# A change to a kernel

A Trainium2 kernel in Tile. Each change is traced through the code before it is run; then its result is given, and at the end why.

## The inputs

The reference program's inputs, by name, type and shape:

~~~text
x: float32 [4096, 512]
adj: int32 [4096, 4096]
L0_gnn_WQ: float32 [512, 512]
L0_gnn_WK: float32 [512, 512]
L0_gnn_WV: float32 [512, 512]
L0_gnn_we: float32 [1, 64]
L0_gnn_be: float32 [1]
L1_gnn_W_self: float32 [512, 512]
L1_gnn_b_self: float32 [512]
L1_gnn_W_nb: float32 [512, 512]
L1_gnn_b_nb: float32 [512]
L1_gnn_W_comb: float32 [1024, 512]
L1_gnn_b_comb: float32 [512]
~~~

## The kernel

This version passes the check below. Parts that the changes do not touch are left out, as marked.

~~~python
from contextlib import ExitStack
import concourse.bass as bass
import concourse.tile as tile
from concourse import mybir
from concourse.bass import ds, ts
from concourse.masks import make_identity
from concourse._compat import with_exitstack
F32 = mybir.dt.float32
BF16 = mybir.dt.bfloat16
I32 = mybir.dt.int32
AF = mybir.ActivationFunctionType
ALU = mybir.AluOpType
AX = mybir.AxisListType
PSUM = bass.MemoryType.PSUM
DRAM = bass.MemoryType.DRAM
P = 128
D = 512
NC = D // P
H = 8
HD = D // H
EPS = 1e-5
NEG = -1.0e30
FLOOR = -1.0e29
TIE = -(2.0**-25)
def layernorm(nc, pool, x, xn, n):
    st = pool.tile([P, n, 6], F32, tag="ln_st", name="ln_st")
    mv = pool.tile([P, n, 2], F32, tag="ln_mv", name="ln_mv")
# ... lines 28 to 30 left out
    v = pool.tile([P, n], F32, tag="ln_v", name="ln_v")
    nc.vector.tensor_scalar(v, mv[:, :, 1], EPS, None, ALU.add)
    s = pool.tile([P, n], F32, tag="ln_s", name="ln_s")
    nc.scalar.activation(s, v, AF.Sqrt)
    r = pool.tile([P, n], F32, tag="ln_r", name="ln_r")
    nc.vector.reciprocal(r, s)
    c = pool.tile([P, n], F32, tag="ln_c", name="ln_c")
# ... lines 38 to 45 left out
def split3(nc, pool, src, d1, d2, d3, shape):
    nc.scalar.copy(d1, src)
    r = pool.tile(shape, F32, tag="split_r", name="split_r")
    nc.vector.tensor_tensor(r, src, d1, ALU.subtract)
    nc.scalar.copy(d2, r)
    nc.vector.tensor_tensor(d3, r, d2, ALU.subtract)
# ... lines 52 to 69 left out
):
    nc = tc.nc
    N = x.shape[0]
    KT = N // P
    TB = 4
    NB = KT // TB
    CH = 512
    NCH = N // CH
    HALF = N // 2
    G8 = 8
    NG = KT // G8
    GPH = NG // 2
    QCH = 1024
    dram = ctx.enter_context(tc.tile_pool(name="dram", bufs=1, space=DRAM))
    qT_d = dram.tile([2, KT, P, 2, P], F32, tag="qT_d", name="qT_d")
    kT_d = dram.tile([2, P, N], F32, tag="kT_d", name="kT_d")
    vS_d = dram.tile([P, KT, 4, 3, HD], BF16, tag="vS_d", name="vS_d")
    mT_d = dram.tile([KT, P, KT, P], BF16, tag="mT_d", name="mT_d")
    x1_d = dram.tile([N, D], F32, tag="x1_d", name="x1_d")
    cpool = ctx.enter_context(tc.tile_pool(name="const", bufs=1))
    ident = cpool.tile([P, P], F32, tag="ident", name="ident")
    make_identity(nc, ident)
    identb = cpool.tile([P, P], BF16, tag="identb", name="identb")
    nc.vector.tensor_copy(identb, ident)
    deg = cpool.tile([P, KT, N // QCH], F32, tag="deg", name="deg")
    with ExitStack() as l0:
        rpool = l0.enter_context(tc.tile_pool(name="resident", bufs=1))
        kT = rpool.tile([P, 2, N], F32, tag="kT", name="kT")
        vS = rpool.tile([P, KT, 4, 3, HD], BF16, tag="vS", name="vS")
        e_all = rpool.tile([P, KT, H], F32, tag="e_all", name="e_all")
        with ExitStack() as pa:
            wp = pa.enter_context(tc.tile_pool(name="w", bufs=1))
            ap = pa.enter_context(tc.tile_pool(name="a", bufs=2))
            pst = pa.enter_context(tc.tile_pool(name="pst", bufs=2, space=PSUM))
            psm = pa.enter_context(tc.tile_pool(name="psm", bufs=4, space=PSUM))
            pse = pa.enter_context(tc.tile_pool(name="pse", bufs=1, space=PSUM))
            def load_x(b):
                xt = ap.tile([P, TB, D], F32, tag="xt", name="xt")
                nc.sync.dma_start(
                    xt, x[ds(b * TB * P, TB * P), :].rearrange("(t p) f -> p t f", p=P)
                )
                return xt
            nxt = load_x(0)
            ws = []
            for name, w in (("wq", wqT), ("wk", wkT), ("wv", wvT)):
                t = wp.tile([P, NC, D], F32, tag=name, name=name)
# ... lines 116 to 118 left out
            web = wp.tile([P, 2], F32, tag="web", name="web")
# ... lines 120 to 124 left out
            beb = wp.tile([P, 1], F32, tag="beb", name="beb")
            nc.gpsimd.dma_start(beb, be.rearrange("(o d) -> o d", o=1).to_broadcast([P, 1]))
            for b in range(NB):
# ... lines 128 to 130 left out
                xn = ap.tile([P, TB, D], F32, tag="xn", name="xn")
                layernorm(nc, ap, xt, xn, TB)
                hT = ap.tile([P, NC, TB * P], F32, tag="hT", name="hT")
                for t in range(TB):
                    pt = pst.tile([P, NC, P], F32, tag="pt", name="pt")
# ... lines 136 to 138 left out
                qst = ap.tile([P, NC, TB * P], F32, tag="qst", name="qst")
                kst = ap.tile([P, 2, TB * P], F32, tag="kst", name="kst")
                for w_s, isq in ((wq_s, True), (wk_s, False)):
                    for e in range(NC):
                        pm = psm.tile([P, TB * P], F32, tag="pm", name="pm")
# ... lines 144 to 165 left out
                vst = ap.tile([P, TB, 4, 3, HD], BF16, tag="vst", name="vst")
                for t in range(TB):
                    pm = psm.tile([P, H, HD], F32, tag="pm", name="pv")
# ... lines 169 to 183 left out
                    pe = pse.tile([P, H], F32, tag="pe", name="pe")
# ... lines 185 to 196 left out
        with ExitStack() as pb:
            bp = pb.enter_context(tc.tile_pool(name="b", bufs=2))
            b3 = pb.enter_context(tc.tile_pool(name="b3", bufs=3))
            ps_s = pb.enter_context(tc.tile_pool(name="ps_s", bufs=2, space=PSUM))
            ps_t = pb.enter_context(tc.tile_pool(name="ps_t", bufs=2, space=PSUM))
            ps_a = pb.enter_context(tc.tile_pool(name="ps_a", bufs=2, space=PSUM))
            def load_tile(g, qt):
                qT = bp.tile([P, 2, P], F32, tag="qT", name="qT")
                nc.sync.dma_start(qT, qT_d[g, qt])
                xg = bp.tile([P, 2 * P], F32, tag="xg", name="xg")
                nc.sync.dma_start(xg, x[ts(qt, P), ts(g, 2 * P)])
                am = bp.tile([P, N], BF16, tag="am", name="am")
                for j in range(N // QCH):
                    at = b3.tile([P, QCH], I32, tag="adj", name="adj")
# ... lines 211 to 215 left out
            def mask_out(qt, am):
                for j in range(N // QCH):
                    mk = bp.tile([P, QCH], BF16, tag="mk", name="mk")
# ... lines 219 to 222 left out
                    pt = ps_t.tile([P, G8, P], BF16, tag="pt", name="ptm")
                    for i in range(G8):
                        nc.tensor.transpose(pt[:, i, :], mk[:, ts(i, P)], identb)
                    mT = bp.tile([P, G8, P], BF16, tag="mT", name="mT")
                    nc.scalar.copy(mT, pt)
                    nc.gpsimd.dma_start(mT_d[qt, :, ts(j, G8), :], mT)
            def compare(u, s, hf):
                S, m = u["S"][s], u["m"][s]
                hd = b3.tile([P, HALF], BF16, tag="hd", name="hd")
                nc.vector.tensor_scalar(
                    hd, S[:, ts(hf, HALF)], m[:, 1:2], TIE, ALU.subtract, ALU.is_ge
                )
                u["hd"][s, hf] = hd
            def scores(u, j):
                g, qt, pr = u["at"]
                for s in range(2):
                    pss = ps_s.tile([P, CH], F32, tag=f"ps{s}", name=f"ps{s}")
# ... lines 240 to 269 left out
            def transposed(u, k):
                s, gi = divmod(k, NG)
                hd = u["hd"][s, gi // GPH]
                pt = ps_t.tile([P, G8, P], BF16, tag="pt", name="pt")
                for i in range(G8):
                    nc.tensor.transpose(
                        pt[:, i, :], hd[:, ts((gi % GPH) * G8 + i, P)], identb
                    )
                hT = b3.tile([P, G8, P], BF16, tag="hdT", name="hdT")
                if k % 2 == 0:
                    nc.scalar.copy(hT, pt)
                else:
                    nc.vector.tensor_copy(hT, pt)
                return hT
            def values(u, k, hT):
                g, qt, pr = u["at"]
                s, gi = divmod(k, NG)
                if gi == 0:
                    u["av"] = ps_a.tile([P, 3 * HD], F32, tag="av", name="av")
# ... lines 289 to 297 left out
                if gi == NG - 1:
# ... lines 299 to 304 left out
                    if pr == 1 and s == 1:
                        xo = bp.tile([P, 2 * P], F32, tag="xo", name="xo")
# ... lines 307 to 313 left out
            NK = 2 * NG
            for ti in range(len(tiles) + 1):
                for pr in range(2):
                    u = None
                    if ti < len(tiles):
                        g, qt = tiles[ti]
                        if pr == 0:
                            qT, xg, am = loaded
                            o = bp.tile([P, 2 * P], F32, tag="o", name="o")
                        if g == 1 and qt == 0:
                            nc.sync.dma_start(kT[:, pr, :], kT_d[pr])
                        u = {
                            "at": (g, qt, pr), "qT": qT, "xg": xg, "am": am, "o": o,
                            "S": [b3.tile([P, N], F32, tag="S", name="S") for _ in range(2)],
                            "m": [b3.tile([P, 2], F32, tag=f"m{s}", name=f"m{s}") for s in range(2)],
# ... lines 329 to 333 left out
                    for j in range(max(NCH, NK)):
                        if u is not None and j < NCH:
                            scores(u, j)
                        if prev is not None and j < NK:
                            if j == GPH - 1:
                                compare(prev, 1, 0)
# ... lines 340 to 344 left out
                            hT = h1
                        if u is not None and j == NCH // 2 - 1:
                            rowmax(u, 0)
                    if prev is not None:
                        values(prev, NK - 1, hT)
                        pg, pqt, ppr = prev["at"]
                        if (pg, pqt) == (0, KT - 1):
                            nc.sync.dma_start(
                                vS[:, :, 2 * ppr : 2 * ppr + 2], vS_d[:, :, 2 * ppr : 2 * ppr + 2]
                            )
                    if u is not None:
                        rowmax(u, 1)
                        compare(u, 0, 0)
                        compare(u, 0, 1)
                        if pr == 0:
                            if g == 0:
                                mask_out(qt, am)
                        if pr == 0 and ti + 1 < len(tiles):
                            loaded = load_tile(*tiles[ti + 1])
                    prev = u
    with ExitStack() as l1:
        rp = l1.enter_context(tc.tile_pool(name="l1res", bufs=1))
        rdeg = rp.tile([P, KT], F32, tag="rdeg", name="rdeg")
# ... lines 368 to 370 left out
        Gs = rp.tile([P, KT, 3, D], BF16, tag="Gs", name="Gs")
        R = rp.tile([P, KT, D], F32, tag="R", name="R")
        with ExitStack() as pf:
            fp = pf.enter_context(tc.tile_pool(name="fold", bufs=1))
            pst = pf.enter_context(tc.tile_pool(name="pst1", bufs=2, space=PSUM))
            psm = pf.enter_context(tc.tile_pool(name="psm1", bufs=4, space=PSUM))
            wS = fp.tile([P, NC, D], F32, tag="wS", name="wS")
            wN = fp.tile([P, NC, D], F32, tag="wN", name="wN")
            bb = fp.tile([P, D], F32, tag="bb", name="bb")
            nc.sync.dma_start(bb, bcomb.rearrange("(o d) -> o d", o=1).to_broadcast([P, D]))
            with tc.tile_pool(name="foldtmp", bufs=1) as ft:
                for k, (wT, bias, dst) in enumerate(((wselfT, bself, wS), (wnbT, bnb, wN))):
                    wt = ft.tile([P, NC, D], F32, tag="wt", name="wt")
                    nc.sync.dma_start(wt, wT.rearrange("(c p) f -> p c f", p=P))
                    wc = ft.tile([P, NC, D], F32, tag="wc", name="wc")
                    nc.sync.dma_start(wc, wcomb[ts(k, D), :].rearrange("(c p) f -> p c f", p=P))
                    bc = ft.tile([P, NC], F32, tag="bc", name="bc")
                    nc.sync.dma_start(bc, bias.rearrange("(c p) -> p c", p=P))
                    bw = ft.tile([P, NC, P], F32, tag="bw", name="bw")
                    for c in range(NC):
                        nc.vector.tensor_copy(bw[:, c, :], bc[:, c : c + 1].to_broadcast([P, P]))
                    for i in range(NC):
                        pm = psm.tile([P, D], F32, tag="pm", name="pmw")
                        for c in range(NC):
# ... lines 395 to 397 left out
                            )
                        nc.scalar.copy(dst[:, i, :], pm)
                    pm = psm.tile([P, D], F32, tag="pm", name="pmb")
                    for c in range(NC):
# ... lines 402 to 405 left out
            fq = pf.enter_context(tc.tile_pool(name="f2", bufs=2))
            for qt in range(KT):
                xt = fq.tile([P, 1, D], F32, tag="xt", name="xt1")
                nc.sync.dma_start(xt[:, 0, :], x1_d[ts(qt, P), :])
                xn = fq.tile([P, 1, D], F32, tag="xn", name="xn1")
                layernorm(nc, fq, xt, xn, 1)
                pt = pst.tile([P, NC, P], F32, tag="pt", name="pt1")
                for c in range(NC):
                    nc.tensor.transpose(pt[:, c, :], xn[:, 0, ts(c, P)], ident)
                hT = fq.tile([P, NC, P], F32, tag="hT", name="hT1")
                nc.scalar.activation(hT, pt, AF.Relu)
                pg = psm.tile([P, D], F32, tag="pm", name="pg")
                pr_ = psm.tile([P, D], F32, tag="pm", name="pr")
                for dst, w in ((pg, wN), (pr_, wS)):
                    for c in range(NC):
                        nc.tensor.matmul(
                            dst, hT[:, c, :], w[:, c, :], start=(c == 0), stop=(c == NC - 1)
                        )
                split3(nc, fq, pg, Gs[:, qt, 0, :], Gs[:, qt, 1, :], Gs[:, qt, 2, :], [P, D])
                nc.vector.tensor_tensor(R[:, qt, :], pr_, bb, ALU.add)
        with ExitStack() as pc:
            cp = pc.enter_context(tc.tile_pool(name="c", bufs=3))
            psc = pc.enter_context(tc.tile_pool(name="psc", bufs=2, space=PSUM))
            for qt in range(KT):
                mT = cp.tile([P, KT, P], BF16, tag="mT1", name="mT1")
                nc.sync.dma_start(mT, mT_d[qt])
                x1 = cp.tile([P, D], F32, tag="x1", name="x1")
                nc.sync.dma_start(x1, x1_d[ts(qt, P), :])
                pa_ = psc.tile([P, D], F32, tag="agg", name="agg")
                for kt in range(KT):
                    for t in range(3):
                        nc.tensor.matmul(
                            pa_, mT[:, kt, :], Gs[:, kt, t, :],
                            start=(kt == 0 and t == 0), stop=(kt == KT - 1 and t == 2),
                        )
                y = cp.tile([P, D], F32, tag="y", name="y")
                nc.vector.scalar_tensor_tensor(
                    y, pa_, rdeg[:, qt : qt + 1], R[:, qt, :], ALU.mult, ALU.add
                )
                nc.vector.scalar_tensor_tensor(y, y, 0.0, x1, ALU.max, ALU.add)
                nc.gpsimd.dma_start(out[ts(qt, P), :], y)
SEG = 256
NPL = 4096 // SEG
LIST = 24
LEV = 4
BINS = 32
META = 64
M_PEN = LIST
M_DEG = 2 * LIST
M_LN = M_DEG + 1
M_RD = M_LN + 2
ROW = D + META
M_X = ROW
ROWX = ROW + D
CAPS = (24, 15, 14, 13, 12, 12, 12, 11, 11, 11, 10, 10, 10, 10, 9, 9,
        9, 9, 9, 8, 8, 8, 8, 8, 7, 7, 7, 7, 6, 6, 6, 5)
GRP = 4
GMAX = 6
DENSE = 8
MAGIC = 0x5F3759DF
def stats_of(nc, pool, x, mv):
    st = pool.tile([P, 6], F32, tag="st_s", name="st_s")
    nc.vector.bn_stats(st, x)
    nc.vector.bn_aggr(mv, st)
def newton(nc, pool, v, r, n, steps):
    c = pool.tile([P, n], F32, tag="nw_c", name="nw_c")
    for _ in range(steps):
        nc.vector.tensor_tensor(c, r, r, ALU.mult)
        nc.vector.tensor_tensor(c, c, v, ALU.mult)
        nc.vector.tensor_scalar(c, c, -0.5, 1.5, ALU.mult, ALU.add)
        nc.vector.tensor_tensor(r, r, c, ALU.mult)
# ... lines 477 to 479 left out
):
    nc = tc.nc
    N = x.shape[0]
    KT = N // P
    TB = 2
    NB = KT // TB
    dram = ctx.enter_context(tc.tile_pool(name="sdram", bufs=1, space=DRAM))
    K_d = dram.tile([N + P, ROWX], F32, tag="K_d", name="K_d")
    V_d = dram.tile([N * H, HD], F32, tag="V_d", name="V_d")
    G_d = dram.tile([N + P, D], F32, tag="G_d", name="G_d")
    W_d = dram.tile([N, SEG], F32, tag="W_d", name="W_d")
    X1_d = dram.tile([N, D], F32, tag="X1_d", name="X1_d")
    cp = ctx.enter_context(tc.tile_pool(name="sconst", bufs=1))
    ident = cp.tile([P, P], F32, tag="sid", name="sid")
    make_identity(nc, ident)
    identb = cp.tile([P, P], BF16, tag="sidb", name="sidb")
    nc.vector.tensor_copy(identb, ident)
    beb = cp.tile([P, 1], F32, tag="sbe", name="sbe")
    nc.gpsimd.dma_start(beb, be.rearrange("(o d) -> o d", o=1).to_broadcast([P, 1]))
    hio = cp.tile([P, H], F32, tag="hio", name="hio")
    nc.gpsimd.iota(hio, [[1, H]], base=0, channel_multiplier=0, allow_small_or_imprecise_dtypes=True)
    ones = cp.tile([P, P], F32, tag="s1", name="s1")
    nc.vector.memset(ones, 1.0)
    flags = cp.tile([P, KT], F32, tag="flags", name="flags")
    nc.vector.memset(flags, 0.0)
    nfl = [0]
    def flag_col():
        nfl[0] += 1
        return flags[:, nfl[0] - 1 : nfl[0]]
    perm = cp.tile([P, KT], I32, tag="perm", name="perm")
    sidx = cp.tile([P, KT, LIST], I32, tag="sidx", name="sidx")
    smeta = cp.tile([P, KT, 8], F32, tag="smeta", name="smeta")
    cnts = cp.tile([P, KT], F32, tag="cnts", name="cnts")
    wN = cp.tile([P, NC, D], F32, tag="swN", name="swN")
    bb = cp.tile([P, D], F32, tag="sbb", name="sbb")
    wp = ctx.enter_context(tc.tile_pool(name="sw", bufs=1))
    hT = wp.tile([P, KT, NC, P], F32, tag="hT_R", name="hTall")
    ws = {}
    def load_w(name, w, tag):
        t = wp.tile([P, NC, D], F32, tag=tag, name=name)
        nc.sync.dma_start(t, w.rearrange("(c p) f -> p c f", p=P))
        ws[name] = t
    V_w = V_d.rearrange("(n h) d -> n (h d)", h=H)
    def project(dst, h, w):
        for c in range(NC):
            nc.tensor.matmul(dst, h[:, c, :], w[:, c, :], start=(c == 0), stop=(c == NC - 1))
    def values(t, ps, pool, eng):
        pv = ps.tile([P, D], F32, tag="pm", name="pv")
        project(pv, hT[:, t], ws["wv"])
        vs = pool.tile([P, D], F32, tag="gs", name="vs")
        nc.scalar.activation(vs, pv, AF.Copy, scale=1.0 / H)
        eng.dma_start(V_w[ts(t, P), :], vs)
    EARLY_V = 22
    with ExitStack() as pa:
        lp = pa.enter_context(tc.tile_pool(name="sl", bufs=1))
        li = pa.enter_context(ExitStack())
        ap = li.enter_context(tc.tile_pool(name="sa", bufs=2))
        a3 = li.enter_context(tc.tile_pool(name="sa3", bufs=3))
        pst = pa.enter_context(tc.tile_pool(name="spst", bufs=2, space=PSUM))
        psm = pa.enter_context(tc.tile_pool(name="spsm", bufs=3, space=PSUM))
        psw = pa.enter_context(tc.tile_pool(name="spsw", bufs=2, space=PSUM))
        XB = 4
        def load_x(b):
            xt = ap.tile([P, XB, D], F32, tag="xt", name="xt")
            nc.sync.dma_start(
                xt, x[ds(b * XB * P, XB * P), :].rearrange("(t p) f -> p t f", p=P)
            )
            return xt
        def load_adj(t):
            halves = []
            for j in range(2):
                at = a3.tile([P, N // 2], I32, tag="adjt", name="adjt")
                nc.sync.dma_start(at, adj[ts(t, P), ts(j, N // 2)])
                halves.append(at)
            j, c = divmod(t * P, N // 2)
            blk = halves[j][:, c : c + P]
# ... lines 556 to 558 left out
            )
            return halves
        nxt = load_x(0)
        load_w("wk", wkT, "w_a")
        zero = lp.tile([P, D], F32, tag="s0", name="s0")
        nc.vector.memset(zero, 0.0)
        for c in range(0, ROWX, D):
            w = min(D, ROWX - c)
            nc.gpsimd.dma_start(K_d[N : N + P, c : c + w], zero[:, 0:w])
        nc.gpsimd.dma_start(G_d[N : N + P, :], zero)
        web = lp.tile([P, H, HD], F32, tag="swe", name="swe")
        for h in range(H):
            nc.gpsimd.dma_start(web[:, h, :], we.to_broadcast([P, HD]))
        planes = lp.tile([P, NPL, P], BF16, tag="planes", name="planes")
        for s in range(NPL):
            nc.gpsimd.tensor_scalar(planes[:, s, :], ident, float(2 ** (s + 8)), None, ALU.mult)
        jrow = lp.tile([P, SEG], BF16, tag="jrow", name="jrow")
        nc.gpsimd.iota(jrow, [[1, SEG]], base=0, channel_multiplier=0, allow_small_or_imprecise_dtypes=True)
        tri = lp.tile([P, P], BF16, tag="tri", name="tri")
# ... lines 578 to 582 left out
        onesb = lp.tile([P, P], BF16, tag="onesb", name="onesb")
        nc.vector.memset(onesb, 1.0)
        binv = lp.tile([P, BINS, KT], F32, tag="binv", name="binv")
# ... lines 586 to 589 left out
        pio = lp.tile([P, P], F32, tag="pio", name="pio")
        nc.gpsimd.iota(pio, [[1, P]], base=0, channel_multiplier=0, allow_small_or_imprecise_dtypes=True)
        pcol = lp.tile([P, 1], F32, tag="pcol", name="pcol")
        nc.gpsimd.iota(pcol, [[0, 1]], base=0, channel_multiplier=1, allow_small_or_imprecise_dtypes=True)
        sgb = lp.tile([P, 1], F32, tag="sgb", name="sgb")
        nc.vector.memset(sgb, -200.0)
        dg = lp.tile([P, KT], I32, tag="dg", name="dg")
        nc.gpsimd.dma_start(
            dg, bass.AP(tensor=adj.tensor, offset=adj.offset, ap=[[N + 1, P], [P * (N + 1), KT]])
        )
        selfs = lp.tile([P, KT], F32, tag="selfs", name="selfs")
        nc.gpsimd.tensor_scalar(selfs, dg, 0.0, None, ALU.is_gt)
        slot0 = lp.tile([P, KT], F32, tag="slot0", name="slot0")
# ... lines 603 to 607 left out
        top = lp.tile([P, KT, LIST], F32, tag="top", name="top")
        meta = lp.tile([P, KT, META], F32, tag="meta", name="meta")
        nc.gpsimd.memset(meta, 0.0)
        deg = meta[:, :, M_DEG]
        def words(t, at):
            pw = psw.tile([P, SEG], F32, tag="pw", name="pw")
            nc.tensor.matmul(pw, identb, jrow, start=True, stop=False)
            for j in range(2):
                mk = ap.tile([P, N // 2], BF16, tag="mkt", name="mkt")
# ... lines 617 to 619 left out
                for i in range(NPL // 2):
# ... lines 621 to 624 left out
                    )
            return pw
        def top24(dst, src, w1, w2):
            nc.vector.max(dst[:, 0:8], src)
            nc.vector.match_replace(w1, dst[:, 0:8], src, 0.0)
            nc.vector.max(dst[:, 8:16], w1)
            nc.vector.match_replace(w2, dst[:, 8:16], w1, 0.0)
            nc.vector.max(dst[:, 16:24], w2)
        def words_top(t, pw):
            ww = ap.tile([P, SEG], F32, tag="ww", name="ww")
            nc.scalar.copy(ww, pw)
            nc.gpsimd.dma_start(W_d[ts(t, P), :], ww)
            w1 = ap.tile([P, SEG], F32, tag="w1", name="w1")
            w2 = ap.tile([P, SEG], F32, tag="w2", name="w2")
            top24(top[:, t, :], pw, w1, w2)
        BATCHES = (0, 10, 20, 28, KT)
        NBM = 10
        def decode(t0, n):
            W = n * LIST
            src = top[:, t0 : t0 + n, :].rearrange("p t l -> p (t l)")
            nc.vector.tensor_reduce(flag_col(), top[:, t0 : t0 + n, LIST - 1], AX.X, ALU.max)
            wi = lp.tile([P, NBM * LIST], I32, tag="d_wi", name="d_wi")[:, :W]
            nc.vector.tensor_copy(wi, src)
            ji = lp.tile([P, NBM * LIST], I32, tag="d_ji", name="d_ji")[:, :W]
            nc.vector.tensor_scalar(ji, wi, SEG - 1, None, ALU.bitwise_and)
            jf = lp.tile([P, NBM * LIST], F32, tag="d_jf", name="d_jf")[:, :W]
            nc.vector.tensor_scalar(jf, ji, float(1 - 127 * SEG), None, ALU.add)
            nc.vector.tensor_scalar(wi, wi, 8, None, ALU.logical_shift_right)
            wf = lp.tile([P, NBM * LIST], F32, tag="d_wf", name="d_wf")[:, :W]
            nc.vector.tensor_copy(wf, wi)
            cand = lp.tile([P, NBM, LEV, LIST], F32, tag="d_cand", name="d_cand")[:, :n]
            eb = lp.tile([P, NBM * LIST], I32, tag="d_eb", name="d_eb")[:, :W]
            pb = lp.tile([P, NBM * LIST], I32, tag="d_pb", name="d_pb")[:, :W]
# ... lines 658 to 670 left out
            lf = lp.tile([P, NBM, LIST], F32, tag="d_lf", name="d_lf")[:, :n]
            w1 = lp.tile([P, LEV * LIST], F32, tag="d_w1", name="d_w1")
            w2 = lp.tile([P, LEV * LIST], F32, tag="d_w2", name="d_w2")
# ... lines 674 to 680 left out
            z = lp.tile([P, NBM, LIST], F32, tag="d_z", name="d_z")[:, :n]
# ... lines 682 to 702 left out
        for t in range(KT):
            b, i = divmod(t, XB)
            if i == 0:
# ... lines 706 to 708 left out
                mv = ap.tile([P, XB, 2], F32, tag="mv", name="mv")
                for k in range(XB):
                    stats_of(nc, ap, xt[:, k, :], mv[:, k, :])
                v = ap.tile([P, XB], F32, tag="rs_v", name="rs_v")
                nc.vector.tensor_scalar(v, mv[:, :, 1], EPS, None, ALU.add)
                g = ap.tile([P, XB], I32, tag="rs_h", name="rs_h")
                nc.vector.tensor_scalar(g, v.bitcast(I32), 1, None, ALU.logical_shift_right)
                rs = ap.tile([P, XB], F32, tag="rs_r", name="rs_r")
# ... lines 717 to 725 left out
            hn = ap.tile([P, D], F32, tag="hn", name="hn")
# ... lines 727 to 730 left out
            pw = words(t, at)
            if pend is not None:
                words_top(*pend)
                if pend[0] + 1 in BATCHES:
# ... lines 735 to 737 left out
            pt = pst.tile([P, NC, P], F32, tag="pt", name="pt")
            for c in range(NC):
                nc.tensor.transpose(pt[:, c, :], hn[:, ts(c, P)], ident)
            nc.scalar.copy(hT[:, t], pt)
            pk = psm.tile([P, D], F32, tag="pm", name="pk")
            project(pk, hT[:, t], ws["wk"])
            ks = ap.tile([P, D], F32, tag="ks", name="ks")
# ... lines 745 to 758 left out
        fo = pa.enter_context(tc.tile_pool(name="sfo", bufs=2))
        late_v = list(range(EARLY_V, KT))
        def more_values(n):
            for t in late_v[:n]:
                values(t, psm, fo, nc.gpsimd)
            del late_v[:n]
        more_values(4)
        rk = pa.enter_context(tc.tile_pool(name="srk", bufs=1))
        degc = rk.tile([P, KT], F32, tag="degc", name="degc")
        nc.vector.tensor_scalar(degc, deg, float(BINS - 1), None, ALU.min)
        oh = rk.tile([P, BINS, KT], BF16, tag="r_oh", name="r_oh")
# ... lines 770 to 772 left out
        tot = rk.tile([P, BINS * KT], F32, tag="r_tot", name="r_tot")
        acc = rk.tile([P, BINS * KT], F32, tag="r_acc", name="r_acc")
        ohf = oh.rearrange("p b t -> p (b t)")
        HF = BINS * KT // 2
        for k in range(2):
            p_t = psm.tile([P, HF], F32, tag="pm", name="r_pt")
            nc.tensor.matmul(p_t, onesb, ohf[:, ts(k, HF)], start=True, stop=True)
            nc.scalar.copy(tot[:, ts(k, HF)], p_t)
        more_values(2)
        one = binv.rearrange("p b t -> p (b t)")
# ... lines 783 to 785 left out
        for k in range(2):
            p_p = psm.tile([P, HF], F32, tag="pm", name="r_pp")
# ... lines 788 to 794 left out
        rank = rk.tile([P, KT], I32, tag="rank", name="rank")
        nc.vector.tensor_copy(rank, degc)
        ri = rk.tile([P, 2, KT], I32, tag="r_i", name="r_i")
        nc.vector.tensor_scalar(ri[:, 0, :], rank, P - 1, None, ALU.bitwise_and)
        nc.vector.tensor_scalar(ri[:, 1, :], rank, 7, None, ALU.logical_shift_right)
        rf = rk.tile([P, 2, KT], F32, tag="r_f", name="r_f")
        nc.vector.tensor_copy(rf, ri)
        ohr = rk.tile([P, KT, KT], F32, tag="r_ohr", name="r_ohr")
# ... lines 803 to 806 left out
        tk = rk.tile([P, KT, 2, KT], BF16, tag="r_tk", name="r_tk")
# ... lines 808 to 811 left out
        ohp = rk.tile([P, KT, P], BF16, tag="r_ohp", name="r_ohp")
# ... lines 813 to 816 left out
        pp = psm.tile([P, 2, KT], F32, tag="pm", name="r_pm")
# ... lines 818 to 821 left out
        p0 = rk.tile([P, KT], F32, tag="r_p0", name="r_p0")
        nc.vector.tensor_copy(p0, pp[:, 0, :])
        nc.vector.scalar_tensor_tensor(perm, pp[:, 1, :], float(P), p0, ALU.mult, ALU.add)
    with ExitStack() as pb:
        bp = pb.enter_context(tc.tile_pool(name="sb", bufs=2))
        xp = pb.enter_context(tc.tile_pool(name="sbx", bufs=8))
        gp = pb.enter_context(tc.tile_pool(name="sg", bufs=4))
        psq = pb.enter_context(tc.tile_pool(name="spsq", bufs=2, space=PSUM))
        pst = pb.enter_context(tc.tile_pool(name="spst2", bufs=2, space=PSUM))
        psm = pb.enter_context(tc.tile_pool(name="spsm2", bufs=4, space=PSUM))
        pb.enter_context(tc.manual_schedule())
        def gather(dst, src, idx):
            nc.gpsimd.indirect_dma_start(
                out=dst, out_offset=None, in_=src,
                in_offset=bass.IndirectOffsetOnAxis(ap=idx, axis=0),
            )
        def transposed(src):
            pt = pst.tile([P, NC, P], F32, tag="tr", name="tr")
            for c in range(NC):
                nc.tensor.transpose(pt[:, c, :], src[:, ts(c, P)], ident)
            return pt
        st = [dict() for _ in range(KT)]
        def rows(r):
            km = xp.tile([P, ROWX], F32, tag="km", name="km", bufs=8)
            gather(km, K_d[:, :], perm[:, r : r + 1])
            st[r].update(km=km, xg=km[:, M_X:ROWX])
        def lists(r):
            nc.vector.tensor_copy(sidx[:, r, :], st[r]["km"][:, D : D + LIST])
        def query_norm(r):
            s = st[r]
            nc.scalar.copy(smeta[:, r, :], s["km"][:, D + M_DEG : D + M_DEG + 8])
            s["hq"] = bp.tile([P, D], F32, tag="hn", name="hq")
            nc.scalar.activation(
                s["hq"], s["xg"], AF.Relu, bias=smeta[:, r, M_LN + 1 - M_DEG : M_LN + 2 - M_DEG],
                scale=smeta[:, r, M_LN - M_DEG : M_LN + 1 - M_DEG],
            )
        def query_turn(r):
            st[r]["hqp"] = transposed(st[r]["hq"])
        def query_copy(r):
            s = st[r]
            s["hqT"] = bp.tile([P, NC, P], F32, tag="hqT", name="hqT")
            nc.scalar.copy(s["hqT"], s["hqp"])
        def query(r):
            s = st[r]
            s["q"] = psq.tile([P, D], F32, tag="q", name="q")
            project(s["q"], s["hqT"], ws["wq"])
        def key_gathers(r):
            S = CAPS[r]
            tiles = [(st[r]["km"][:, 0:D].unsqueeze(1), 0, 1)]
            todo = []
            for g0 in range(1, S, GRP):
                g = min(GRP, S - g0)
                kg = gp.tile([P, GRP, D], F32, tag="kg", name="kg")
                for i in range(g):
                    todo.append((kg[:, i, :], K_d[:, :], sidx[:, r, g0 + i : g0 + i + 1]))
                tiles.append((kg[:, :g, :], g0, g))
            st[r]["kg"] = tiles
            return todo
        def value_gathers(r):
            s = st[r]
            s["o"] = xp.tile([P, D], F32, tag="o", name="o", bufs=2)
            return [(s["o"][:, ts(h, HD)], V_d[:, :], s["vi"][:, h : h + 1]) for h in range(H)]
        def scores(r):
            s = st[r]
            sc = bp.tile([P, LIST, H], F32, tag="sc", name="sc")
            for kk, g0, g in s["kg"]:
                pr = bp.tile([P, GRP, D], F32, tag="pr", name="pr", bufs=1)
# ... lines 889 to 891 left out
                nc.vector.tensor_reduce(
                    sc[:, g0 : g0 + g, :],
                    pr[:, :g, :].rearrange("p g (h d) -> p g h d", h=H), AX.X, ALU.add,
                )
            s["sc"] = sc
        def winners(r):
            s = st[r]
            S = CAPS[r]
            sc = s["sc"]
# ... lines 901 to 906 left out
            m = bp.tile([P, H], F32, tag="m", name="m")
# ... lines 908 to 920 left out
            win = bp.tile([P, H], F32, tag="win", name="win")
# ... lines 922 to 925 left out
            vi = xp.tile([P, H], I32, tag="vi", name="vi")
            nc.vector.tensor_tensor(vi, win, hio, ALU.add)
            s["vi"] = vi
        def layer1_stats(r):
            s = st[r]
            xo = xp.tile([P, D], F32, tag="xo", name="xo", bufs=2)
            nc.vector.tensor_tensor(xo, s["xg"], s["o"], ALU.add)
            nc.sync.dma_start(X1_d[ts(r, P), :], xo)
            mv = bp.tile([P, 2], F32, tag="mv1", name="mv1")
            stats_of(nc, bp, xo, mv)
            v = bp.tile([P, 1], F32, tag="v1", name="v1")
            nc.vector.tensor_scalar(v, mv[:, 1:2], EPS, None, ALU.add)
            rs = bp.tile([P, 1], F32, tag="rs1", name="rs1")
            nc.scalar.activation(rs, v, AF.Sqrt)
            s.update(xo=xo, mv=mv, v=v, rs=rs)
        def layer1_norm(r):
            s = st[r]
            xo, mv, v, rs = (s[k] for k in ("xo", "mv", "v", "rs"))
            nc.vector.reciprocal(rs, rs)
            newton(nc, bp, v, rs, 1, 1)
            nb = bp.tile([P, 1], F32, tag="nb1", name="nb1")
            nc.vector.scalar_tensor_tensor(nb, mv[:, 0:1], -1.0, rs, ALU.mult, ALU.mult)
            hn = bp.tile([P, D], F32, tag="hn1", name="hn1")
            nc.scalar.activation(hn, xo, AF.Relu, bias=nb, scale=rs)
            s["hn"] = hn
        def layer1_turn(r):
            st[r]["hnp"] = transposed(st[r]["hn"])
        def layer1_copy(r):
            s = st[r]
            s["hT1"] = bp.tile([P, NC, P], F32, tag="hT1", name="hT1")
            nc.scalar.copy(s["hT1"], s["hnp"])
        def layer1(r):
            s = st[r]
            for k, w in (("pg", wN), ("pr", wS)):
                s[k] = psm.tile([P, D], F32, tag="pm", name=k)
                project(s[k], s["hT1"], w)
        def layer1_move(r):
            s = st[r]
            s["gs"] = bp.tile([P, D], F32, tag="gs", name="gs")
            nc.scalar.copy(s["gs"], s["pg"])
        def layer1_out(r):
            s = st[r]
            own = bp.tile([P, D], F32, tag="own", name="own", bufs=1)
            nc.vector.scalar_tensor_tensor(
                own, s["pg"], smeta[:, r, M_RD + 1 - M_DEG : M_RD + 2 - M_DEG], bb,
                ALU.mult, ALU.add,
            )
            nc.vector.tensor_tensor(R[:, r, :], s["pr"], own, ALU.add)
        def scatter(r):
            nc.gpsimd.indirect_dma_start(
                out=G_d[:, :], out_offset=bass.IndirectOffsetOnAxis(ap=perm[:, r : r + 1], axis=0),
                in_=st[r]["gs"], in_offset=None,
            )
            st[r] = None
        nc.sync.dma_start(bb, bcomb.rearrange("(o d) -> o d", o=1).to_broadcast([P, D]))
        F = wp.tile([P, 4 * NC + 2, D], F32, tag="hT_R", name="sF")
        for k, (wT, bias) in enumerate(((wselfT, bself), (wnbT, bnb))):
# ... lines 983 to 987 left out
            bc = cp.tile([P, NC], F32, tag=f"bc{k}", name="bc")
# ... lines 989 to 993 left out
        wS = wp.tile([P, NC, D], F32, tag="w_b", name="swS")
        folded = [None, None]
        def fold(k):
            folded[k] = []
            wc = F[:, ds((2 * k + 1) * NC, NC), :]
            for i in range(NC):
                pm = psm.tile([P, D], F32, tag="pm", name="pmw")
                project(pm, F[:, ds(2 * k * NC, NC), ts(i, P)], wc)
                folded[k].append(pm)
        def fold_copy(k):
            for i, pm in enumerate(folded[k]):
                nc.scalar.copy((wS, wN)[k][:, i, :], pm)
            folded[k] = psm.tile([P, D], F32, tag="pm", name="pmb")
            project(
                folded[k], F[:, 4 * NC + k, :].rearrange("p (c q) -> p c q", q=P),
                F[:, ds((2 * k + 1) * NC, NC), :],
            )
        def fold_bias(k):
            nc.vector.tensor_tensor(bb, folded[k], bb, ALU.add)
# ... lines 1013 to 1016 left out
        def dense_words():
            wg = bp.tile([P, DENSE, SEG], F32, tag="pr", name="wg", bufs=1)
            for r in range(DENSE):
                gather(wg[:, r, :], W_d[:, :], perm[:, r : r + 1])
            return wg
        def dense_turn(wg):
            wT = wp.tile([P, 2, DENSE, P], I32, tag="w_a", name="wT")
            for a in range(0, DENSE, 2):
                pt = pst.tile([P, NC, P], F32, tag="tr", name="tr")
                for h in range(2):
                    for b in range(2):
                        nc.tensor.transpose(pt[:, 2 * h + b, :], wg[:, a + b, ts(h, P)], ident)
                nc.vector.tensor_copy(
                    wT[:, :, a : a + 2, :], pt.rearrange("p (h b) q -> p h b q", h=2)
                )
            return wT
        def on(step, r):
            if 0 <= r < KT:
                return step(r)
            return []
        for i in range(-5, KT + 8):
            if i == 5:
                R = wp.tile([P, KT, D], F32, tag="hT_R", name="sR")
            a, b = on(key_gathers, i), on(value_gathers, i - 2)
            while a or b:
                for q, n in ((a, max(1, round(len(a) / max(1, len(b))))), (b, 1)):
                    for g in q[:n]:
                        gather(*g)
                    del q[:n]
            on(rows, i + 5)
            if i == KT:
                wg = dense_words()
            on(query_copy, i + 2)
            on(layer1_copy, i - 5)
            on(layer1_move, i - 7)
            on(layer1_stats, i - 3)
            on(query_norm, i + 4)
            on(query, i + 1)
            on(layer1, i - 6)
            if i == KT + 2:
                wT = dense_turn(wg)
            for step, k in between.get(i, ()):
                step(k)
            on(scores, i)
            on(layer1_out, i - 7)
            on(scatter, i - 7)
            on(winners, i)
            on(query_turn, i + 3)
            on(layer1_turn, i - 4)
            on(layer1_norm, i - 3)
            on(lists, i + 4)
    fl = ExitStack()
    fp = fl.enter_context(tc.tile_pool(name="sfl", bufs=1))
    over = fp.tile([P, KT], F32, tag="over", name="over")
    r = 0
    while r < KT:
        e = r
        while e < KT and CAPS[e] == CAPS[r]:
            e += 1
        nc.vector.tensor_scalar(
# ... lines 1077 to 1082 left out
    with tc.tile_pool(name="spsf", bufs=1, space=PSUM) as psf:
        fm = fp.tile([P, 1], F32, tag="fm", name="fm")
        nc.vector.tensor_reduce(fm, over, AX.X, ALU.max)
        nc.vector.tensor_scalar(fm, fm, 256.0, None, ALU.is_ge)
        fps = psf.tile([1, 1], F32, tag="fp", name="fp")
        nc.tensor.matmul(fps, fm, ones[:, 0:1], start=True, stop=True)
        fi = cp.tile([1, 1], I32, tag="fi", name="fi")
        nc.vector.tensor_copy(fi, fps)
    fl.close()
    with ExitStack() as pd:
        dp = pd.enter_context(tc.tile_pool(name="sd", bufs=4))
        gp = pd.enter_context(tc.tile_pool(name="sdg", bufs=3))
        psd = pd.enter_context(tc.tile_pool(name="spsd", bufs=1, space=PSUM))
        order = pd.enter_context(ExitStack())
        order.enter_context(tc.manual_schedule())
        dacc = [psd.tile([P, D], F32, tag=f"da{r}", name="da") for r in range(DENSE)]
        masks, keys = {}, {}
        def dense_mask(s):
            mk = gp.tile([P, 2, DENSE, P], F32, tag="mk", name="mk")
            nc.vector.tensor_scalar(
                mk.rearrange("p h b q -> p (h b q)").bitcast(I32),
                wT.rearrange("p h b q -> p (h b q)"), 22 - s, 0x40000000,
                ALU.logical_shift_left, ALU.bitwise_and,
            )
            masks[s] = mk
        def dense_keys(s):
            gk = gp.tile([P, 2, D], F32, tag="gk", name="gk")
            nc.scalar.dma_start(
                gk, G_d[ds(s * SEG, SEG), :].rearrange("(h p) f -> p h f", p=P)
            )
            keys[s] = gk
        def dense_sum(s):
            todo = [(h, r) for h in range(2) for r in range(DENSE)]
            if s == NPL - 1:
                todo.sort(key=lambda hr: hr[1])
            for h, r in todo:
                nc.tensor.matmul(
                    dacc[r], masks[s][:, h, r, :], keys[s][:, h, :],
                    start=(s == 0 and h == 0), stop=(s == NPL - 1 and h == 1),
                )
        def load_x1(r):
            x1 = dp.tile([P, D], F32, tag="x1", name="x1")
            nc.sync.dma_start(x1, X1_d[ts(r, P), :])
            return x1
        def finish(r, acc, by, x1):
            y = dp.tile([P, D], F32, tag="y", name="y")
            nc.vector.scalar_tensor_tensor(y, acc, by, R[:, r, :], ALU.mult, ALU.add)
            nc.vector.scalar_tensor_tensor(y, y, 0.0, x1, ALU.max, ALU.add)
            done.append((r, y))
        def put():
            r, y = done.pop(0)
            nc.gpsimd.indirect_dma_start(
                out=out[:, :], out_offset=bass.IndirectOffsetOnAxis(ap=perm[:, r : r + 1], axis=0),
                in_=y, in_offset=None,
            )
        def halved(g, n):
            while n > 1:
                h = n // 2
                nc.vector.tensor_tensor(
                    g[:, 0:h, :], g[:, 0:h, :], g[:, n - h : n, :], ALU.add
                )
                n -= h
        half = cp.tile([P, DENSE], F32, tag="half", name="half")
        nc.vector.tensor_scalar(half, smeta[:, 0:DENSE, M_RD - M_DEG], 0.5, None, ALU.mult)
        done = []
        for s in range(NPL):
            dense_keys(s)
# ... lines 1150 to 1156 left out
        for r in range(DENSE, KT):
            n = CAPS[r] - 1
            x1 = load_x1(r)
            step = -(-n // -(-n // GMAX))
            parts = []
            for g0 in range(0, n, step):
                g = min(step, n - g0)
                gg = gp.tile([P, GMAX, D], F32, tag="gg", name="gg", bufs=4)
                for i in range(g):
                    nc.gpsimd.indirect_dma_start(
                        out=gg[:, i, :], out_offset=None, in_=G_d[:, :],
                        in_offset=bass.IndirectOffsetOnAxis(
                            ap=sidx[:, r, g0 + i + 1 : g0 + i + 2], axis=0
                        ),
                    )
                halved(gg, g)
                parts.append(gg)
            acc = parts[0][:, 0, :]
            for p in parts[1:]:
                nc.vector.tensor_tensor(acc, acc, p[:, 0, :], ALU.add)
            finish(r, acc, smeta[:, r, M_RD - M_DEG : M_RD + 1 - M_DEG], x1)
            calls += n + 1
            while s < NPL and calls >= pace * (s - 2) + 16:
                dense_mask(s)
                dense_sum(s)
                s += 1
            if len(done) > 2:
                put()
        for k in range(DENSE):
            finish(k, dacc[k], half[:, k : k + 1], load_x1(k))
            put()
        while done:
            put()
        order.close()
    return nc.values_load(fi[0:1, 0:1], min_val=0, max_val=P)
def kernel_body(tc, *args):
    left = sparse_path(tc, *args)
    with tc.If(left > 0):
        general_path(tc, *args)
def program(arrays):
    import concourse.bacc as _bacc
    nc = _bacc.Bacc("TRN2", target_bir_lowering=False, num_devices=1)
    args = [
        nc.dram_tensor(n, a.shape, mybir.dt.from_np(a.dtype), kind="ExternalInput").ap()
        for n, a in arrays.items()
    ]
    args.append(
        nc.dram_tensor("out_dram", arrays["x_dram"].shape, F32, kind="ExternalOutput").ap()
    )
    with tile.TileContext(nc) as tc:
        kernel_body(tc, *args)
    return nc
def layout(inputs):
    import numpy as np
    names = [
        ("x", False), ("adj", False), ("L0_gnn_WQ", True), ("L0_gnn_WK", True),
        ("L0_gnn_WV", True), ("L0_gnn_we", False), ("L0_gnn_be", False),
        ("L1_gnn_W_self", True), ("L1_gnn_b_self", False), ("L1_gnn_W_nb", True),
        ("L1_gnn_b_nb", False), ("L1_gnn_W_comb", False), ("L1_gnn_b_comb", False),
    ]
    return {
        f"{n}_dram": np.ascontiguousarray(np.asarray(inputs[n]).T if t else np.asarray(inputs[n]))
        for n, t in names
    }
def kernel(**inputs):
    from concourse.bass_utils import run_bass_kernel_spmd as _run
    arrays = layout(inputs)
    r = _run(program(arrays), [arrays], core_ids=[0])
    return r.results[0]["out_dram"]
~~~

## The check

Each version is built for the chip and then run in the instruction-level simulator with its race detector on. The run must end, and the outputs must be finite and agree with the reference within bounds. A version can fail by a data race, a semaphore race, a deadlock, NaN or inf, wrong values, a read of memory that it has not written, or a refusal by the build. The simulator fills memory that was never written with NaN and refuses most reads of bytes that still belong to an earlier tile. Tile gives a tile its slot at its first write; tiles of one tag take their slots in the order in which the code first writes them, while other ready work may be reordered; a deadlock over slots is found when the kernel is built. The race detector takes semaphore waits and drains, with what follows from them, as order. Queue order serves between TensorE's matmuls and transposes, except in the row-tile case below; on another engine it does not order a compute instruction's write after an earlier compute instruction's read, whatever the distance. It also counts as data races, when nothing orders them, two engines on one PSUM bank and 32-partition quadrant, reads included; two matmuls from different row tiles of one tiling mode into one bank and quadrant; and two Pool instructions in which different Q7 cores both read or both write the same 16 partitions, the cores being counted from each operand's start partition. A wait on an engine's compute instruction covers its earlier compute instructions. Most reads of SBUF or PSUM bytes last written under another tensor's name are refused, padding included.

## Change 1, to the kernel above

~~~diff
--- before.py
+++ after.py
@@ -831,10 +831,23 @@
         psm = pb.enter_context(tc.tile_pool(name="spsm2", bufs=4, space=PSUM))
         pb.enter_context(tc.manual_schedule())
         def gather(dst, src, idx):
-            nc.gpsimd.indirect_dma_start(
+            last[0] = nc.gpsimd.indirect_dma_start(
                 out=dst, out_offset=None, in_=src,
                 in_offset=bass.IndirectOffsetOnAxis(ap=idx, axis=0),
             )
+        def put_rows(dst, r, src):
+            if puts and puts[-1] is last[0]:
+                nc.gpsimd.memset(gap, 0.0)
+            new = nc.gpsimd.indirect_dma_start(
+                out=dst, out_offset=bass.IndirectOffsetOnAxis(ap=perm[:, r : r + 1], axis=0),
+                in_=src, in_offset=None,
+            )
+            for old in puts:
+                tc.declare_no_dep(new.ins, old.ins, reason="disjoint rows")
+            puts.append(new)
+            last[0] = new
+        puts, last = [], [None]
+        gap = cp.tile([P, 1], F32, tag="gap", name="gap")
         def transposed(src):
             pt = pst.tile([P, NC, P], F32, tag="tr", name="tr")
             for c in range(NC):
@@ -972,10 +985,7 @@
             )
             nc.vector.tensor_tensor(R[:, r, :], s["pr"], own, ALU.add)
         def scatter(r):
-            nc.gpsimd.indirect_dma_start(
-                out=G_d[:, :], out_offset=bass.IndirectOffsetOnAxis(ap=perm[:, r : r + 1], axis=0),
-                in_=st[r]["gs"], in_offset=None,
-            )
+            put_rows(G_d[:, :], r, st[r]["gs"])
             st[r] = None
         nc.sync.dma_start(bb, bcomb.rearrange("(o d) -> o d", o=1).to_broadcast([P, D]))
         F = wp.tile([P, 4 * NC + 2, D], F32, tag="hT_R", name="sF")
@@ -1034,36 +1044,60 @@
             if 0 <= r < KT:
                 return step(r)
             return []
-        for i in range(-5, KT + 8):
+        LAST = {
+            "value": {KT - 1: KT},
+            "stats": {KT - 1: KT + 1},
+            "turn": {KT - 3: KT, KT - 2: KT + 1, KT - 1: KT + 1},
+            "copy": {KT - 3: KT + 1, KT - 2: KT + 2, KT - 1: KT + 3},
+            "layer1": {
+                KT - 5: KT, KT - 4: KT + 1, KT - 3: KT + 2, KT - 2: KT + 2, KT - 1: KT + 3
+            },
+            "move": {
+                KT - 5: KT + 1, KT - 4: KT + 2, KT - 3: KT + 3, KT - 2: KT + 3, KT - 1: KT + 4
+            },
+        }
+        def late(step, kind, i, lag):
+            out_ = []
+            for r in range(KT):
+                if LAST[kind].get(r, r + lag) == i:
+                    out_ += step(r) or []
+            return out_
+        for i in range(-5, KT + 5):
             if i == 5:
                 R = wp.tile([P, KT, D], F32, tag="hT_R", name="sR")
-            a, b = on(key_gathers, i), on(value_gathers, i - 2)
+            if i == KT:
+                late(layer1_stats, "stats", i, 3)
+            a, b = on(key_gathers, i), late(value_gathers, "value", i, 2)
             while a or b:
                 for q, n in ((a, max(1, round(len(a) / max(1, len(b))))), (b, 1)):
                     for g in q[:n]:
                         gather(*g)
                     del q[:n]
             on(rows, i + 5)
-            if i == KT:
-                wg = dense_words()
             on(query_copy, i + 2)
-            on(layer1_copy, i - 5)
-            on(layer1_move, i - 7)
-            on(layer1_stats, i - 3)
+            late(layer1_copy, "copy", i, 5)
+            late(layer1_move, "move", i, 7)
+            if i >= KT:
+                late(layer1_out, "move", i, 7)
+            if i != KT:
+                late(layer1_stats, "stats", i, 3)
             on(query_norm, i + 4)
             on(query, i + 1)
-            on(layer1, i - 6)
-            if i == KT + 2:
+            late(layer1, "layer1", i, 6)
+            if i == KT + 3:
                 wT = dense_turn(wg)
             for step, k in between.get(i, ()):
                 step(k)
             on(scores, i)
-            on(layer1_out, i - 7)
-            on(scatter, i - 7)
+            if i < KT:
+                late(layer1_out, "move", i, 7)
+            late(scatter, "move", i, 7)
+            if i == KT + 1:
+                wg = dense_words()
             on(winners, i)
+            late(layer1_norm, "stats", i, 3)
             on(query_turn, i + 3)
-            on(layer1_turn, i - 4)
-            on(layer1_norm, i - 3)
+            late(layer1_turn, "turn", i, 4)
             on(lists, i + 4)
     fl = ExitStack()
     fp = fl.enter_context(tc.tile_pool(name="sfl", bufs=1))
@@ -1121,20 +1155,16 @@
                     start=(s == 0 and h == 0), stop=(s == NPL - 1 and h == 1),
                 )
         def load_x1(r):
-            x1 = dp.tile([P, D], F32, tag="x1", name="x1")
+            x1 = dp.tile([P, D], F32, tag="x1", name="x1", bufs=6)
             nc.sync.dma_start(x1, X1_d[ts(r, P), :])
             return x1
         def finish(r, acc, by, x1):
-            y = dp.tile([P, D], F32, tag="y", name="y")
+            y = dp.tile([P, D], F32, tag="y", name="y", bufs=8)
             nc.vector.scalar_tensor_tensor(y, acc, by, R[:, r, :], ALU.mult, ALU.add)
             nc.vector.scalar_tensor_tensor(y, y, 0.0, x1, ALU.max, ALU.add)
             done.append((r, y))
         def put():
-            r, y = done.pop(0)
-            nc.gpsimd.indirect_dma_start(
-                out=out[:, :], out_offset=bass.IndirectOffsetOnAxis(ap=perm[:, r : r + 1], axis=0),
-                in_=y, in_offset=None,
-            )
+            put_rows(out[:, :], *done.pop(0))
         def halved(g, n):
             while n > 1:
                 h = n // 2
@@ -1145,6 +1175,7 @@
         half = cp.tile([P, DENSE], F32, tag="half", name="half")
         nc.vector.tensor_scalar(half, smeta[:, 0:DENSE, M_RD - M_DEG], 0.5, None, ALU.mult)
         done = []
+        puts.clear()
         for s in range(NPL):
             dense_keys(s)
         ahead = 3
@@ -1163,12 +1194,7 @@
                 g = min(step, n - g0)
                 gg = gp.tile([P, GMAX, D], F32, tag="gg", name="gg", bufs=4)
                 for i in range(g):
-                    nc.gpsimd.indirect_dma_start(
-                        out=gg[:, i, :], out_offset=None, in_=G_d[:, :],
-                        in_offset=bass.IndirectOffsetOnAxis(
-                            ap=sidx[:, r, g0 + i + 1 : g0 + i + 2], axis=0
-                        ),
-                    )
+                    gather(gg[:, i, :], G_d[:, :], sidx[:, r, g0 + i + 1 : g0 + i + 2])
                 halved(gg, g)
                 parts.append(gg)
             acc = parts[0][:, 0, :]
@@ -1182,9 +1208,10 @@
                 s += 1
             if len(done) > 2:
                 put()
-        for k in range(DENSE):
-            finish(k, dacc[k], half[:, k : k + 1], load_x1(k))
-            put()
+            if r == KT - 2:
+                for k in range(DENSE):
+                    finish(k, dacc[k], half[:, k : k + 1], load_x1(k))
+                    put()
         while done:
             put()
         order.close()
~~~

### Trace

1. The hunks, in order.
 - Hunk 1: `gather` records its instruction in `last[0]`. New `put_rows` scatters through `perm`, drops dependencies between puts, and may add a Pool `memset(gap, 0.0)`. `gap` is [P,1] F32 in `cp`.
 - Hunk 2: `scatter` goes through `put_rows` into `G_d`.
 - Hunk 3: the loop ends at KT+4 instead of KT+7. `LAST` compresses the tail, `dense_words` moves to KT+1 and `dense_turn` to KT+3, and `layer1_norm` is listed before the turns. Tags: o, xo, hn1, tr, hT1, pm, gs, own, pr, w_a.
 - Hunk 4: `x1` gets 6 slots, `y` gets 8, and `put` goes through `put_rows`.
 - Hunks 5 to 7: `puts.clear()`, `gather` in the last phase, and the dense finishes at `r == KT - 2`.

2. Does each row run each step once? KT = 32 and i runs from -5 to 36. `late` calls `step(r)` where `LAST[kind].get(r, r + lag) == i`, one i per r. First trips: stats(0) at 3, turn(0) at 4, copy(0) at 5, layer1(0) at 6, move/out/scatter(0) at 7. A middle row 16 gives 19, 20, 21, 22, 23, unchanged. Tail:
 - value: 30 and 31 at 32.
 - stats and norm: 29 at 32; 30 and 31 at 33.
 - turn: 28 and 29 at 32; 30 and 31 at 33.
 - copy: 27 at 32; 28 and 29 at 33; 30 at 34; 31 at 35.
 - layer1: 26 and 27 at 32; 28 at 33; 29 and 30 at 34; 31 at 35.
 - move, out and scatter: 25 at 32; 26 and 27 at 33; 28 at 34; 29 and 30 at 35; 31 at 36.
 Every producer precedes its consumer, and 36 is the last trip, so nothing is dropped.

3. Can two rows in one trip exhaust the two-slot tags?
 - `o`: o(30) and o(31) at 32 take the slots of 28 and 29. stats(29) reads o(29), and `if i == KT: late(layer1_stats...)` puts it ahead of the gathers.
 - `xo`, `mv1`, `v1`, `rs1`: 30 and 31 at 33 replace 28 and 29, whose norms ran at 31 and 32.
 - `hn1`: hn(30) and hn(31) at 33 replace hn(28) and hn(29), both turned at 32. In the middle, norm(i-3) replaces hn(i-5), turned one trip before.
 Each slot's last reader is issued before its new writer, so no cycle forms here.

4. The same question for `hT1` and `gs`. hT1(28) and (29) at 33 replace 26 and 27, consumed by layer1 at 32. hT1(30) at 34 replaces 28, consumed at 33, and hT1(31) at 35 replaces 29, consumed at 34. gs(26) and (27) at 33 replace 24 and 25, scattered at 31 and 32; gs(29) and (30) at 35 replace 27 and 28, scattered at 33 and 34.

5. PSUM `tr` has two slots. At 32, copy(27) precedes turn(28) and turn(29). At 33, both copies precede turn(30) and turn(31). At 35, copy(31) precedes `dense_turn`, whose four tiles alternate transpose and DVE copy. Room remains at every step.

6. PSUM `pm` has four slots, and a row takes `pg` and `pr`. At 32, move(25) and out(25) come before layer1(26) and (27), which is why `if i >= KT: late(layer1_out...)` sits early. At 33, 26 and 27 are emptied before layer1(28). At 34, out(28) precedes layer1(29) and (30); at 35, out(29) and out(30) precede layer1(31). Four slots suffice, each tile a full bank, so no two tiles share one.

7. `rows(i+5)` needs the slot of km(i-3), read by stats(i-3), listed later in the same trip. Does that block? Rows are Pool instructions; stats run on DVE, Sync and ACT and need only o(i-3), gathered at i-1. The queues are separate, so no cycle closes; at 32, where stats move up, there are no rows left.

8. `dense_words` at 33 writes `wg` in tag `pr` (bufs=1), 8·256 = 2048 F32, the size of `pr` in `scores`, last used at 31. `wT` in `w_a` is written at 35; `wq` is last read by query(31) at 30. `wg` is complete before the transposes through Tile's own wait.

9. The gap memset: Pool writes SBUF, [128,1], legal. Successive memsets have the same start partition, so each Q7 core writes its own partitions, and nothing reads `gap`. `last` and `gap` are bound before the first `gather` call.

10. Are the puts really disjoint? `perm` gives a node to each (partition, column), and the passing kernel uses it to write every row of `out`, so its columns name different rows. Dropping write-after-write order between puts therefore drops no needed order. The Trainium skill's DMA page says two DMAs through one queue are not ordered, so any G_d read must wait for every put's completion. `declare_no_dep` names only put against put; the gathers still carry reads of the whole `G_d`, and `dense_keys` reads of `SEG` rows of it, against each put. How Tile's history handles several unordered writers is not printed. The zero rows at N are outside the scattered rows.

11. Space in the last phase, in bytes per partition.
 - `wp`: hT_R 65536, w_a 8192, w_b 8192: 81920. A third weight tag would push the earlier phase past about 208 KiB: 81920, about 16100, xp 43264, sg 32768 and sb about 33000 make about 207000 already.
 - `cp`, padded to 32: 512+256+32+32+512+128+128+3072+1024+128+8192+2048+64+32+32 = 16192, plus gap 32 = 16224.
 - `sdg`: gg 49152, mk 24576, gk 12288 = 86016.
 - `sd`: x1 6·2048 = 12288, y 8·2048 = 16384, giving 28672.
 The total is 212832 against about 208 KiB. It fits narrowly, provided the left-out lines allocate nothing more.

12. The dense finishes at r = 30: is `dense_sum(15)` issued by then? The lines that set `pace` are left out. Calls are the sum of CAPS from 8: 198 at r = 31, 193 at r = 30. The while needs 13·pace + 16. The passing kernel needs pace ≤ 14.0; the new place needs pace ≤ 13.6. A pace of 198/16 = 12.4 would need 177, met before r = 30. Only a narrow band breaks it, and no printed line puts pace there.

13. The queue of `done`. After r = 30 it holds 29 and 30. Finish 0 and put 29, finish 1 and put 30, then finish k and put k-2, leaving 6 and 7. r = 31 adds itself and puts 6; the while puts 7 and 31. All 32 rows go out once, at most three y are pending of 8 slots. `dacc[k]` reads wait for stop matmuls; the s = 15 matmuls are sorted by r, and each `dacc[r]` has its own bank.

14. Weighing. No printed line yields a race, a stuck slot or a missing row. The riskiest access is the read of `G_d` after unordered scatters: its closing line is `tc.declare_no_dep(new.ins, old.ins...)`, which names puts only. The narrow space margin and the hidden `pace` come next. The forecast is a pass, with a race on `G_d` as the chief alternative.

Verdict before the run: it passes the check (chance of passing: 68 in 100).

### Result

The version passed the check.

## Why change 1 passed

A near version deadlocked:

~~~text
DeadlockException: Deadlock detected!
Tile pg_7606 (needed by I-7607, InstMatmult from kernel.py::525) is waiting for a slot of tag 'pm' of pool 'spsm2' (bufs=4); all of that tag's slots are held by pg_7574, pg_7584, pr_7579, pr_7589.
If the tiles on a line above must be live at the same time, raise bufs= for their tag or give some of them another tag.
  line 1248, in kernel: r = _run(program(arrays), [arrays], core_ids=[0])
  line 1230, in program: with tile.TileContext(nc) as tc:
~~~

From that version to this one:

~~~diff
--- before.py
+++ after.py
@@ -1078,4 +1078,6 @@
             late(layer1_copy, "copy", i, 5)
             late(layer1_move, "move", i, 7)
+            if i >= KT:
+                late(layer1_out, "move", i, 7)
             if i != KT:
                 late(layer1_stats, "stats", i, 3)
@@ -1088,5 +1090,6 @@
                 step(k)
             on(scores, i)
-            late(layer1_out, "move", i, 7)
+            if i < KT:
+                late(layer1_out, "move", i, 7)
             late(scatter, "move", i, 7)
             if i == KT + 1:
~~~

The easiest break is `pm` with four slots at i = KT + 3 = 35. Rows 29 and 30 ran layer1 at 34 and hold all four; layer1(31) needs two. In the near version `layer1_out` stands after `dense_turn`. The tensor queue then has layer1(31) before the `dense_turn` transposes, while the vector queue has the `dense_turn` copies before out(29), which frees the slots. Each waits for the other. `if i >= KT:` with `late(layer1_out, "move", i, 7)` puts out(29) and out(30) ahead of layer1(31), so the cycle never forms.

The message names pg_7606 waiting on pg_7574, pr_7579, pg_7584 and pr_7589, two layer1 rows of one trip. The row is not named; likely it is 31. From 7594 to 7605 stand twelve ids, close to out and scatter of 28, copy of 31 and moves of 29 and 30. The other pair, 26 and 27, has norm(29) and two turns before layer1(28), more than twelve. The slot wait is from the message, the queue orders from the code. Before the change one row per trip ran layer1, and out(r), at trip r+7, was issued a trip before layer1(r+2), at trip r+8.

On a chip. No chip run of this version is shown, and a pass in the simulator leaves that open.

The trace in hindsight. The forecast was right. Step 6 decided it: out before layer1 at 32 through 35 keeps four slots enough. Its "which is why `if i >= KT: late(layer1_out...)` sits early", tied to 32, is false: there, in the near version, the printed lines put no vector work waiting on layer1(27) before out(25); the cycle needs `dense_turn` at 35. Step 5 placed `dense_turn` but did not set it against `layer1_out`. The recounted 212832 bytes, 198 and 193 calls, and the `LAST` tables hold. Step 8 rested on an unprinted tag for `wq`, step 12 on an unprinted `pace`, step 11 on left-out lines. The pass settles that the space suffices, and for the simulator the `pace` band and the `G_d` ordering.

To carry over. When a change compresses a pipeline's tail so that two rows take a tag's slots in one trip, write out each in-order queue for that trip and the next and check that no instruction ahead of the slot-freeing one waits on work behind the slot-taking one.
